# A change to a kernel

A Trainium2 kernel in raw Bass. Each change is traced through the code before it is run; then its result is given, and at the end why.

## The inputs

From the reference program:

~~~python
kernel_name = 'mk_adaln_attn_ffn_d1_seqx_r8_1ab20b'
~~~

The reference program's inputs, by name, type and shape:

~~~text
x: float32 [128, 32, 256]
itok_B_1_198: int32 [128]
itok_B_0_6: int32 [128]
L0_cond_weights: float32 [200, 32, 32]
L0_attn_W_qkv: float32 [768, 256]
L0_attn_W_out: float32 [256, 256]
L0_cond2_W: float32 [256, 256]
L0_cond2_A: float32 [8, 16, 256]
L0_cond2_Bm: float32 [8, 256, 16]
L0_cond2_scalings: float32 [8]
L0_ffn_w_gate: float32 [256, 1024]
L0_ffn_w_up: float32 [256, 1024]
L0_ffn_w_down: float32 [1024, 256]
~~~

## The kernel

This version passes the check below. Parts that the changes do not touch are left out, as marked.

~~~python
from contextlib import ExitStack
import concourse.bass as bass
from concourse import mybir
F32 = mybir.dt.float32
F32R = mybir.dt.float32r
BF16 = mybir.dt.bfloat16
I32 = mybir.dt.int32
U32 = mybir.dt.uint32
ALU = mybir.AluOpType
ACT = mybir.ActivationFunctionType
P = 128
ATTN_EPS = 1e-09
def adaln_attn_ffn(
    nc: bass.Bass,
    x_rows: bass.AP,
    x_cols: bass.AP,
    cond_idx: bass.AP,
    first_idx: bass.AP,
    adapter_idx: bass.AP,
    cond_w: bass.AP,
    w_qkv: bass.AP,
    w_out: bass.AP,
# ... lines 23 to 31 left out
):
    ROWS, T = x_rows.shape
    B = cond_idx.shape[0]
    S = cond_w.shape[0]
    C = ROWS // B
    NT = 512
    TILES = ROWS // NT
    KH = T // P
    GRP = NT // P
    BPG = P // C
    BPT = NT // C
    MEMB = w_gate.shape[1]
    QB = w_gate.shape[2] // P
    NB = QB * MEMB
    HEAD_SCALE = 16 ** -0.5
    assert KH == 2 and MEMB == 4 and QB == 2 and lora_b.shape[0] == P and B == P
    BANK = {"cond0": 0, "cond1": 1, "k0": 0, "q0": 1, "k1": 0, "q1": 1, "v0": 0, "v1": 1,
            "out0": 0, "out1": 1, "xa": 1, "ada0": 0, "ada1": 1}
    BANK_FIRST = {"cond0": 0, "cond1": 1, "k0": 2, "v0": 3, "q0": 4, "k1": 5, "v1": 6, "q1": 7,
                  "out0": 0, "out1": 1, "xa": 2, "ada0": 0, "ada1": 1}
    BANK_AHEAD = {"cond0": 0, "cond1": 1, "k0": 2, "q0": 4, "k1": 5, "q1": 3, "v0": 6, "v1": 7,
                  "out0": 0, "out1": 1, "xa": 1, "ada0": 0, "ada1": 1}
    BANK_NEXT = {"cond0": 0, "cond1": 1, "k0": 4, "q0": 5, "k1": 3, "q1": 4, "v0": 0, "v1": 1,
                 "out0": 0, "out1": 1, "xa": 1, "ada0": 0, "ada1": 1}
    def table(t):
        return {0: BANK_FIRST, AHEAD: BANK_AHEAD, NEXT: BANK_NEXT}.get(t, BANK)
    PHI = ["k0", "q0", "k1", "q1"]
    def is_first(t):
        return t == 0
    def halves(h):
        return slice(0, KH) if h is None else slice(h, h + 1)
    def through(h):
        return KH if h is None else h + 1
    def count(h):
        return KH if h is None else 1
    AHEAD, NEXT = 1, 2
    CUT = 2
    WIN = 0.375
    def columns(c):
        return slice(0, NT) if c is None else slice(NT // CUT * c, NT // CUT * (c + 1))
    ctx = ExitStack()
    with ctx:
        def sb(name, shape, dt=F32):
            return ctx.enter_context(nc.sbuf_tensor(name, shape, dt))
        def banks(name):
            return ctx.enter_context(nc.psum_tensor(name, [P, 4, NT], F32))
        def sem(name):
            return ctx.enter_context(nc.semaphore(name))
# ... lines 80 to 86 left out
        early = sb("early", [P, 2 * KH * 4 * T], F32R)
        qkv_hi, qkv_lo = (early[:, KH * 3 * T * n:KH * 3 * T * (n + 1)].rearrange("p (h n) -> p h n", h=KH) for n in range(2))
        wo_hi, wo_lo = (early[:, KH * T * n:KH * T * (n + 1)].rearrange("p (h n) -> p h n", h=KH) for n in (6, 7))
        wa_hi, wa_lo = (sb(f"wa_{s}", [P, KH, T], F32R) for s in ("hi", "lo"))
# ... lines 91 to 99 left out
        def sparse_pair(i, m):
            own = late if (i, m) == (TILES - 1, 0) else sparse
            return own[:, 0], own[:, 1]
# ... lines 103 to 117 left out
        xcol = sb("xcol", [P, KH, NT])
        xc_hi, xc_lo = (sb(f"xc_{s}", [P, KH, NT], F32R) for s in ("hi", "lo"))
        x1_hi, x1_lo = xc_hi, xc_lo
        guess = sb("guess", [P, KH, NT])
        phi_own = sb("phi", [P, KH, 2, NT])
# ... lines 123 to 129 left out
        def cond_split(t):
            if t in (AHEAD, NEXT):
                own = slice(KH * (t - AHEAD), KH * (t - AHEAD + 1))
                return sparse[:, 0, own], sparse[:, 1, own]
            return xc_hi, xc_lo
        def top(t):
            return tops[:, t % 2]
        def bottom(t):
            return bottoms[:, t % 2]
        last_wd = top(TILES).rearrange("p h n -> p (h n)").rearrange("p (j n) -> p j n", j=MEMB)
        def phi(t):
            return phi_ahead if t == AHEAD else phi_own
        def expo(t, s):
            return mag[:, 0, s] if t == AHEAD else mag[:, 1, s - 2] if t == NEXT and s >= 2 else guess[:, s % 2]
        def expo_pair(t, d):
            return mag[:, 0, 2 * d:2 * (d + 1)] if t == AHEAD else mag[:, 1, 0:2] if t == NEXT and d == 1 else guess[:]
        first_cond = silu[:, 0, 0:GRP * C].rearrange("p (g d) -> p g d", g=GRP)
        bdiag_next = silu[:, 1].rearrange("p (g d) -> p g d", g=GRP)
        def blocks(t):
            return bdiag_next if t == NEXT else bdiag
        def blocks_in(t):
            return (bdiag_next_in, 16 * BPG) if t == NEXT else (bdiag_in, 16 * BPG * (t if t == AHEAD else t - 1))
        phi_ahead = sb("phi_ahead", [P, KH, 2, NT])
        beats = phi_ahead[:, 0].bitcast(BF16).rearrange("p a (b n) -> p a b n", n=NT)
        inner = sb("inner", [P, 2, NT], BF16)
        wins = sb("wins", [P, NT], BF16)
        carry = sb("carry", [P, NT])
        idle = sb("idle", [P, NT], BF16)
        lmask = sb("lmask", [P, B])
        REST = B - 2 * BPT
        gathered = y[0:BPT].rearrange("p h n -> p (h n)")
        gathered_rest = xcol[0:REST].rearrange("p h n -> p (h n)")
        xrow_ahead = x1[:].rearrange("p h n -> p (h n)").rearrange("p (g t) -> p g t", g=GRP)
        def rows(t):
            return xrow_ahead if t == AHEAD else xrow[:]
        w_sel = nc.dram_tensor("w_sel", (B, C * C), F32).ap()
        low_ps, high_ps = banks("low_ps"), banks("high_ps")
        front_ps, gate_ps = low_ps[:, 0:2], low_ps[:, 2:4]
        up_ps, down_ps = high_ps[:, 0:2], high_ps[:, 2:4]
        all_ps = [front_ps, gate_ps, up_ps, down_ps]
        first_ps = [low_ps, high_ps]
        warm_ps = high_ps[:, BPG - 1, GRP * C:]
        def first_blocks_ps(h):
            return first_ps[h][:, :, 0:GRP * C].rearrange("p b (g d) -> p b g d", g=GRP)
        def by_block(v, h):
            return v[:, h].rearrange("p (g b d) -> p b g d", g=GRP, b=BPG)
        def front_bank(t, name):
            n = table(t)[name]
            return all_ps[n // 2][:, n % 2]
        def front_banks(t, *names):
            a, b = table(t)[names[0]], table(t)[names[-1]]
            assert a // 2 == b // 2 and b - a == len(names) - 1
            return all_ps[a // 2][:, a % 2:b % 2 + 1]
        idle_ready = sem("idle_ready")
        idx_in = sem("idx_in")
        first_idx_in = sem("first_idx_in")
        first_rows_made = sem("first_rows_made")
        first_xrow_in = sem("first_xrow_in")
        first_cond_in = [sem(f"first_cond_in{g}") for g in range(GRP)]
        gather_ahead_in, gather_in = sem("gather_ahead_in"), sem("gather_in")
        gather_out, ahead_out = sem("gather_out"), sem("ahead_out")
        bdiag_zero = sem("bdiag_zero")
        tables_in = sem("tables_in")
        qkv_in, wo_in, wproj_in, gate_in, up_in, wd_in = (
            sem(f"{n}_in") for n in ("qkv", "wo", "wproj", "gate", "up", "wd"))
        w_hi_ready = sem("w_hi_ready")
        w_ready = sem("w_ready")
        tables_ready = sem("tables_ready")
        mask_ready = sem("mask_ready")
        xrow_in, xrow_ahead_in, bdiag_in, bdiag_next_in, xcol_in = (
            sem(f"{n}_in") for n in ("xrow", "xrow_ahead", "bdiag", "bdiag_next", "xcol"))
        cond_made, phi_in_made, v_made, out_made, xa_made, ada_made = (
            sem(f"{n}_made") for n in ("cond", "phi_in", "v", "out", "xa_product", "ada"))
        cond_freed, v_freed, x1_made, xa_freed, ada_freed = (
            sem(n) for n in ("cond_freed", "v_freed", "x1_made", "xa_freed", "ada_freed"))
        phi_parts = sem("phi_parts")
        phi_made = sem("phi_made")
        xc_hi_made, at_hi_made, x1_hi_made, xa_hi_made, h2_hi_made = (
            sem(f"{n}_hi_made") for n in ("xc", "at", "x1", "xa", "h2"))
        k_summed, kv_summed, bottom_made, top_made, slip_made, rough_made = (
            sem(n) for n in ("k_summed", "kv_summed", "bottom_made", "top_made", "slip_made", "rough_made"))
        ln_made, guess_made, at_made = sem("ln_made"), sem("guess_made"), sem("at_made")
        at_ready, x1_ready, xa_ready = sem("at_ready"), sem("x1_ready"), sem("xa_ready")
        gu_made = sem("gu_made")
        silu_made = sem("silu_made")
        hid_made = sem("hid_made")
        mag_made = sem("mag_made")
        sel_step = sem("sel_step")
        sparse_made = sem("sparse_made")
        sparse_hi_made = sem("sparse_hi_made")
        sparse_ready = sem("sparse_ready")
        down_made = sem("down_made")
        y_made = sem("y_made")
        y_begun = sem("y_begun")
        y_stored = sem("y_stored")
        x1_stored = sem("x1_stored")
        last_stored = sem("last_stored")
        last_wd_in = sem("last_wd_in")
        SPLITS = [
            (raw_qkv[:, 0], qkv_hi[:, 0], qkv_lo[:, 0], qkv_in, 16),
            (raw_qkv[:, 1], qkv_hi[:, 1], qkv_lo[:, 1], qkv_in, 16),
            (raw_wo, wo_hi, wo_lo, wo_in, 16),
            (raw_wa, wa_hi[:], wa_lo[:], wproj_in, 48),
# ... lines 233 to 241 left out
        QKV_SPLIT, OUT_SPLIT, PROJ_SPLIT, GATE_UP_SPLIT, ALL_SPLIT = 2, 3, 6, (8, 10), len(SPLITS)
        def made(t, name):
            if name in PHI:
                return phi_in_made, 4 * t + PHI.index(name) + 1
            if name == "xa":
                return xa_made, t + 1
            return {"cond": cond_made, "v": v_made, "out": out_made, "ada": ada_made}[name[:-1]], KH * t + int(name[-1]) + 1
        def freed(t, name):
            if name in PHI:
                return phi_parts, 4 * t + PHI.index(name) + 1
            if name == "xa":
                return xa_freed, t + 1
            return {"cond": cond_freed, "v": v_freed, "out": x1_made, "ada": ada_freed}[name[:-1]], KH * t + int(name[-1]) + 1
        def rows_in(t):
            return (xrow_ahead_in, 16) if t == AHEAD else (xrow_in, 16 * (t if t > AHEAD else t + 1))
        block = ctx.enter_context(nc.Block())
        @block.sync
        def _(sp):
            xrow_v = x_rows.rearrange("(n g p) t -> n p g t", g=GRP, p=P)
            xcol_v = x_cols.rearrange("(h p) (n r) -> n p h r", p=P, r=NT)
            wsel_v = w_sel.rearrange("(n g j) (c d) -> n j c g d", g=GRP, j=BPG, c=C)
            y_v = y_cols.rearrange("(h p) (n r) -> n p h r", p=P, r=NT)
            def load_first_xrow():
                sp.dma_start(xrow[:, 0:GRP // 2], xrow_v[0][:, 0:GRP // 2]).then_inc(first_xrow_in, 16)
                sp.dma_start(xrow[:, GRP // 2:], xrow_v[0][:, GRP // 2:]).then_inc(xrow_in, 16)
            def load_xrow(t):
                if t > AHEAD:
                    sp.wait_ge(*made(0 if t == NEXT else t - 1, "cond1"))
                sp.dma_start(rows(t), xrow_v[t]).then_inc(rows_in(t)[0], 16)
            def load_last_group():
                g = GRP - 1
                sp.wait_ge(first_idx_in, 16)
                for j in range(BPG):
                    own = slice(C * j, C * (j + 1))
                    at = sp.value_load(fidx[C * j:C * j + 1, g:g + 1], min_val=0, max_val=S - 1)
                    sp.dma_start(first_cond[own, g], cond_w[bass.ds(at, 1)].rearrange("s (c d) -> (s c) d", d=C)
                                 ).then_inc(first_cond_in[g], 16)
            def load_bdiag(t):
                if t > NEXT:
                    sp.wait_ge(*made(AHEAD if t == NEXT + 1 else t - 1, "cond1"))
                else:
                    sp.wait_ge(bdiag_zero, t)
                for j in range(BPG):
                    own = slice(C * j, C * (j + 1))
                    sp.dma_start(blocks(t)[own, :, own], wsel_v[t, j]).then_inc(blocks_in(t)[0], 16)
            def load_xcol(t):
                if not is_first(t):
                    sp.wait_ge(*freed(t - 1, "out1"))
                sp.dma_start(xcol[:], xcol_v[t]).then_inc(xcol_in, 16)
            def store_x1(t):
                sp.wait_ge(*freed(t, "out1"))
                sp.dma_start(y_v[t], x1[:]).then_inc(x1_stored, 16)
            sp.dma_start(fidx[:], first_idx).then_inc(first_idx_in, 16)
# ... lines 295 to 337 left out
        def _(pool):
# ... lines 339 to 358 left out
            def add_to_x1(i):
                pool.wait_ge(x1_stored, 16 * (i + 1))
                pool.wait_ge(y_made, KH * (i + 1))
                nc.gpsimd.dma_start(y_v[i], y[:], accum_op=ALU.add).then_inc(y_stored, 16)
            add_to_x1(0)
            for i in range(1, TILES - 1):
                add_to_x1(i)
        @block.tensor
        def _(pe):
            def split_product(ps, terms, start=True, stop=True):
                for n, (w_hi, w_lo, v_hi, v_lo) in enumerate(terms):
                    nc.tensor.matmul(ps, w_hi, v_lo, start=start and n == 0, stop=False)
                    nc.tensor.matmul(ps, w_lo, v_hi, start=False, stop=False)
                    last = nc.tensor.matmul(ps, w_hi, v_hi, start=False, stop=stop and n == len(terms) - 1)
                return last
            def keep_warm(ps, n, emptied=None):
                pe.wait_ge(idle_ready, 1)
                if emptied is not None:
                    pe.wait_ge(*emptied)
                for _ in range(n):
                    nc.tensor.matmul(ps, idle[:, 0:P], idle[:, GRP * C:], start=True, stop=True)
            def cond(t):
                pe.wait_ge(*rows_in(t))
                pe.wait_ge(*blocks_in(t))
                for h in range(KH):
                    pe.wait_ge(*(freed(t - 1, f"cond{h}") if t <= NEXT else freed(t - 2, f"ada{h}")))
                    for g in range(GRP):
                        last = nc.tensor.matmul(front_bank(t, f"cond{h}")[:, P * g:P * (g + 1)],
                                                rows(t)[:, g, P * h:P * (h + 1)], blocks(t)[:, g, :], start=True, stop=True)
                    last.then_inc(cond_made, 1)
            def first_cond_group(g):
                if g == 0:
                    pe.wait_ge(first_xrow_in, 16)
                if g == GRP // 2:
                    pe.wait_ge(*rows_in(0))
                pe.wait_ge(first_cond_in[g], 16 * BPG if g == GRP - 1 else 16)
                for h in range(KH):
                    for j in range(BPG):
                        own = slice(C * j, C * (j + 1))
                        last = nc.tensor.matmul(first_ps[h][:, j, C * g:C * (g + 1)],
                                                xrow[own, g, P * h:P * (h + 1)], first_cond[own, g],
                                                start=True, stop=True)
                    if g == GRP - 1:
                        last.then_inc(cond_made, 1)
            BANK_BEFORE = {"k0": "cond0", "q0": "cond1", "k1": "k0", "q1": "q0", "v0": "k1", "v1": "q1"}
            BANK_BEFORE_AHEAD = {"k0": "k0", "q0": "q0", "k1": "k1", "q1": "v0", "v0": "v1", "v1": "q1"}
            BANK_BEFORE_NEXT = {"k0": (AHEAD, "q0"), "q0": (AHEAD, "k1"), "k1": (AHEAD, "q1"), "q1": (NEXT, "k0"),
                                "v0": (0, "ada0"), "v1": (0, "ada1")}
            def project(t, name):
                col = T * "qkv".index(name[0]) + P * int(name[1])
                if is_first(t):
                    if name == "k0":
                        pe.wait_ge(w_ready, QKV_SPLIT)
                elif t == AHEAD:
                    pe.wait_ge(*freed(t - 1, BANK_BEFORE_AHEAD[name]))
                elif t == NEXT:
                    pe.wait_ge(*freed(*BANK_BEFORE_NEXT[name]))
                else:
                    pe.wait_ge(*freed(t, BANK_BEFORE[name]))
                for k in range(KH):
                    if name == "k0":
                        pe.wait_ge(*freed(t, f"cond{k}"))
                    hi, lo = cond_split(t)
                    last = split_product(front_bank(t, name), [
                        (qkv_hi[:, k, col:col + P], qkv_lo[:, k, col:col + P], hi[:, k], lo[:, k])],
                        start=k == 0, stop=k == KH - 1)
                last.then_inc(made(t, name)[0], 1)
            def out_proj(t):
                if is_first(t):
                    pe.wait_ge(w_ready, OUT_SPLIT)
                for k in range(KH):
                    pe.wait_ge(at_ready, KH * t + k + 1)
                    for h in range(KH):
                        if k == 0 and t == 0:
                            pe.wait_ge(*freed(NEXT, f"cond{h}"))
                        elif k == 0 and t == TILES - 1:
                            pe.wait_ge(*freed(t - 1, f"ada{h}"))
                        elif k == 0:
                            pe.wait_ge(*freed(t + 1, f"v{h}"))
                        last = split_product(front_bank(t, f"out{h}"), [
                            (wo_hi[:, k, P * h:P * (h + 1)], wo_lo[:, k, P * h:P * (h + 1)], xc_hi[:, k], xc_lo[:, k])],
                            start=k == 0, stop=k == KH - 1)
                        if k == KH - 1:
                            last.then_inc(out_made, 1)
            def lora_in(t):
                if is_first(t):
                    pe.wait_ge(w_ready, PROJ_SPLIT)
                    pe.wait_ge(*freed(t + 1, "k0"))
                for k in range(KH):
                    pe.wait_ge(x1_ready, KH * t + k + 1)
                    last = split_product(front_bank(t, "xa"), [(la_hi[:, k], la_lo[:, k], x1_hi[:, k], x1_lo[:, k])],
                                         start=k == 0, stop=k == KH - 1)
                last.then_inc(xa_made, 1)
            def adapted(t):
                def from_x1(h):
                    cols = slice(P * h, P * (h + 1))
                    split_product(front_bank(t, f"ada{h}"), [
                        (wa_hi[:, k, cols], wa_lo[:, k, cols], x1_hi[:, k], x1_lo[:, k]) for k in range(KH)], stop=False)
                def from_adapter(h):
                    cols = slice(P * h, P * (h + 1))
                    split_product(front_bank(t, f"ada{h}"), [(lb_hi[:, cols], lb_lo[:, cols], xa_hi[:], xa_lo[:])],
                                  start=False).then_inc(ada_made, 1)
                from_x1(0)
                if is_first(t):
                    from_x1(1)
                pe.wait_ge(xa_ready, t + 1)
                from_adapter(0)
                if not is_first(t):
                    from_x1(1)
                from_adapter(1)
            def gate_up(i, b):
                m, j = divmod(b, MEMB)
                cols = slice(P * m, P * (m + 1))
                if is_first(i) and b == 0:
                    pe.wait_ge(*freed(NEXT, "q1"))
                if is_first(i) and j == 0:
                    pe.wait_ge(w_ready, GATE_UP_SPLIT[m])
                def gate(ks):
                    return split_product(gate_ps[:, b % 2], [
                        (gate_hi[:, k, j, cols], gate_lo[:, k, j, cols], h2_hi[:, k], h2_lo[:, k])
                        for k in ks], start=ks[0] == 0, stop=ks[-1] == KH - 1)
                def up(ks):
                    return split_product(up_ps[:, b % 2], [
                        (up_hi[:, k, j, cols], up_lo[:, k, j, cols], h2_hi[:, k], h2_lo[:, k])
                        for k in ks], start=ks[0] == 0, stop=ks[-1] == KH - 1)
                if b == 0:
                    pe.wait_ge(*freed(i, "ada0"))
                if not (is_first(i) and b < 2):
                    pe.wait_ge(silu_made, NB * i + b - 1)
                if b == 0:
                    gate([0])
                else:
                    gate([0, 1]).then_inc(gu_made, 1)
                if not (is_first(i) and b < 2):
                    pe.wait_ge(hid_made, NB * i + b - 1)
                if b == 0:
                    up([0])
                    pe.wait_ge(*freed(i, "ada1"))
                    gate([1]).then_inc(gu_made, 1)
                    up([1]).then_inc(gu_made, 1)
                else:
                    up([0, 1]).then_inc(gu_made, 1)
            def down(i, m):
                if is_first(i) and m == 0:
                    pe.wait_ge(w_ready, ALL_SPLIT)
                    pe.wait_ge(*freed(AHEAD, "v1"))
                if m == 0 and not is_first(i) and i < TILES - 1:
                    pe.wait_ge(y_made, KH * i)
                bank = front_ps if i == TILES - 1 else down_ps
                for j in range(MEMB):
                    pe.wait_ge(sparse_ready, NB * i + MEMB * m + j + 1)
                    for h in range(KH):
                        last = member(i, m, h, j, bank, start=(m == 0 and j == 0), stop=(m == QB - 1 and j == MEMB - 1))
                    last.then_inc(down_made, 1)
            def member(i, m, h, j, bank, start, stop):
                out = slice(P * h, P * (h + 1))
                sparse_hi, sparse_lo = sparse_pair(i, m)
                return split_product(bank[:, h], [
                    (wd_hi[:, m, j, out], wd_lo[:, m, j, out], sparse_hi[:, j], sparse_lo[:, j])],
                    start=start, stop=stop)
            def last_down(i, c):
# ... lines 520 to 522 left out
                bank = down_ps if c == 1 else front_ps
                cols = columns(c)
                for j in range(MEMB):
                    pe.wait_ge(sparse_made, NB * i + MEMB * (QB - 1 + c) + j + 1)
                    for h in range(KH):
                        last = nc.tensor.matmul(bank[:, h, cols], last_wd[:, j, P * h:P * (h + 1)],
                                                hid[:, QB - 1, j, cols], start=c == 1 and j == 0, stop=j == MEMB - 1)
                        if j == MEMB - 1:
                            last.then_inc(down_made, 1)
            def step_1():
                cond(3)
                gate_up(1, 1)
                gate_up(1, 2)
                project(3, "k0")
                project(3, "q0")
                down(0, 0)
# ... lines 539 to 594 left out
            def step(i):
                t, u = i + 1, i + 2
                cond(u)
                gate_up(i, 0)
                project(u, "k0")
                project(u, "q0")
                gate_up(i, 1)
# ... lines 602 to 644 left out
            def head():
# ... lines 646 to 649 left out
                first_cond_group(3)
                project(0, "k0")
                project(0, "v0")
                project(0, "q0")
                project(0, "k1")
                project(0, "v1")
                cond(1)
                project(0, "q1")
                project(1, "k0")
                project(1, "q0")
                cond(2)
                project(1, "k1")
                project(1, "q1")
                project(1, "v0")
                out_proj(0)
                project(1, "v1")
                project(2, "k0")
                lora_in(0)
                project(2, "q0")
                adapted(0)
                project(2, "k1")
                project(2, "q1")
                project(2, "v0")
                project(2, "v1")
                gate_up(0, 0)
                gate_up(0, 1)
                gate_up(0, 2)
                gate_up(0, 3)
                gate_up(0, 4)
                out_proj(1)
                gate_up(0, 5)
                gate_up(0, 6)
                lora_in(1)
                gate_up(0, 7)
                adapted(1)
                gate_up(1, 0)
            head()
            step_1()
            step_2()
            step_3()
            for i in range(4, TILES - 2):
                step(i)
            late_step(TILES - 2)
            last_step()
        @block.scalar
        def _(act):
            def exp_ln_set():
                nc.scalar.preload_act_table_set("natural_log_exp_and_others")
            def silu_set():
                nc.scalar.preload_act_table_set("silu_and_others")
            def split_weight(n):
                raw, hi, _, arrived, count = SPLITS[n]
                act.wait_ge(arrived, count)
                nc.scalar.copy(hi, raw).then_inc(w_hi_ready, 1)
            def cond_hi(t):
                for h in range(KH):
                    act.wait_ge(*made(t, f"cond{h}"))
                    if t > NEXT and h == 0:
                        act.wait_ge(*made(t - 2, "ada1"))
                    if is_first(t):
                        nc.scalar.copy(by_block(xc_hi, h), first_blocks_ps(h)).then_inc(xc_hi_made, 1)
                    else:
                        nc.scalar.copy(cond_split(t)[0][:, h], front_bank(t, f"cond{h}")).then_inc(xc_hi_made, 1)
            def phi_terms(t, s):
                ps = front_bank(t, PHI[s])
                act.wait_ge(*made(t, PHI[s]))
                if s >= 2 and t not in (AHEAD, NEXT):
                    act.wait_ge(phi_made, 4 * t + s - 1)
                if s == 0 and t > NEXT:
                    act.wait_ge(at_made, KH * t)
                    act.wait_ge(top_made, KH * t)
                if s == 0 and t == NEXT:
                    act.wait_ge(at_made, KH)
                if s == 2 and t == NEXT:
                    act.wait_ge(w_ready, PROJ_SPLIT)
                if t == AHEAD:
                    act.wait_ge(w_ready, OUT_SPLIT if s == PHI.index("q1") else QKV_SPLIT)
                nc.scalar.activation(expo(t, s), ps, ACT.Exp)
                nc.scalar.activation(phi(t)[:, s // 2, s % 2], ps, ACT.Relu).then_inc(phi_parts, 1)
            def guess_inverse(t, d=None):
                part = halves(d)
                if is_first(t):
                    act.wait_ge(tables_ready, 3)
                act.wait_ge(bottom_made, KH * t + through(d))
                act.wait_ge(phi_made, 4 * (t + 1) if t != AHEAD else 4 * NEXT + 2)
                nc.scalar.activation(guess[:, part], bottom(t)[:, part], ACT.Ln, bias=eps[:]).then_inc(ln_made, count(d))
                act.wait_ge(ln_made, KH * t + through(d))
                nc.scalar.activation(guess[:, part], guess[:, part], ACT.Exp, scale=-1.0).then_inc(guess_made, count(d))
            def attn_hi(t, d):
                act.wait_ge(at_made, KH * t + d + 1)
                if is_first(t):
                    act.wait_ge(*made(t, "q1"))
                elif NEXT <= t < TILES - 1:
                    act.wait_ge(*made(t + 1, "v1"))
                else:
                    act.wait_ge(*made(t - 1, "ada1"))
                nc.scalar.copy(xc_hi[:, d], top(t)[:, d]).then_inc(at_hi_made, 1)
            def x1_hi_part(t, h):
                act.wait_ge(*freed(t, f"out{h}"))
                nc.scalar.copy(x1_hi[:, h], x1[:, h]).then_inc(x1_hi_made, 1)
            def xa_hi_part(t):
                act.wait_ge(*freed(t, "xa"))
                nc.scalar.copy(xa_hi[:], xa[:]).then_inc(xa_hi_made, 1)
            def h2_hi_part(t, h):
                act.wait_ge(*made(t, f"ada{h}"))
                if not is_first(t):
                    act.wait_ge(gu_made, 2 * NB * t)
                nc.scalar.copy(h2_hi[:, h], front_bank(t, f"ada{h}")).then_inc(h2_hi_made, 1)
            def silu_gate(i, b):
                act.wait_ge(gu_made, 2 * (NB * i + b) + 1)
                if not (is_first(i) and b < 2):
                    act.wait_ge(hid_made, NB * i + b - 1)
                nc.scalar.activation(silu[:, b % 2], gate_ps[:, b % 2], ACT.Silu).then_inc(silu_made, 1)
            def magnitude(i, b):
                m, j = divmod(b, MEMB)
                act.wait_ge(hid_made, NB * i + b + 1)
                if is_first(i) and b < MEMB + 2:
                    act.wait_ge(phi_made, 4 * AHEAD + b // 2 * 2 + 2 if b < MEMB else 4 * (NEXT + 1))
                if is_first(i) and b >= MEMB + 2:
                    act.wait_ge(w_ready, ALL_SPLIT - 1)
                nc.scalar.activation(mag[:, m, j], hid[:, m, j], ACT.Abs).then_inc(mag_made, 1)
            def sparse_hi_part(i, m, a):
                pair = slice(2 * a, 2 * (a + 1))
                act.wait_ge(sparse_made, NB * i + MEMB * m + 2 * (a + 1))
                if is_first(i) and m == 0:
                    act.wait_ge(*made(AHEAD + a, "v1"))
                elif (i, m) == (TILES - 1, 0):
                    act.wait_ge(*made(i, "out1"))
                else:
                    act.wait_ge(down_made, NB * i + MEMB * (m - 1) + 2 * (a + 1))
                sparse_hi = sparse_pair(i, m)[0]
                nc.scalar.copy(sparse_hi[:, pair], hid[:, m, pair]).then_inc(sparse_hi_made, 1)
            def down_out(i):
                act.wait_ge(down_made, NB * (i + 1))
                if not is_first(i):
                    act.wait_ge(y_stored, 16 * i)
                for h in range(KH):
                    nc.scalar.copy(y[:, h], down_ps[:, h]).then_inc(y_made, 1)
            def step_1():
                cond_hi(3)
# ... lines 790 to 1049 left out
                magnitude(0, 0)
                attn_hi(1, 1)
                split_weight(9)
                silu_gate(0, 2)
                split_weight(10)
                silu_gate(0, 3)
                magnitude(0, 1)
                magnitude(0, 2)
                magnitude(0, 3)
                silu_gate(0, 4)
                x1_hi_part(1, 0)
                x1_hi_part(1, 1)
                magnitude(0, 4)
                silu_gate(0, 5)
                silu_gate(0, 6)
                split_weight(11)
                xa_hi_part(1)
                magnitude(0, 5)
                magnitude(0, 6)
                h2_hi_part(1, 0)
                sparse_hi_part(0, 0, 0)
                silu_gate(0, 7)
                h2_hi_part(1, 1)
                sparse_hi_part(0, 0, 1)
            head()
            step_1()
            step_2()
            step_3()
            for i in range(4, TILES - 2):
                step(i)
            late_step(TILES - 2)
            last_step()
        @block.vector
        def _(dve):
            def f32(ap):
                return ap.bitcast(F32)
            def split_weight(n):
                raw, hi, lo, _, _ = SPLITS[n]
                dve.wait_ge(w_hi_ready, n + 1)
                nc.vector.tensor_tensor(lo, raw, f32(hi), ALU.subtract).then_inc(w_ready, 1)
            def cond_lo(t, h=None):
                part = halves(h)
                dve.wait_ge(xc_hi_made, KH * t + through(h))
                names = [f"cond{n}" for n in range(KH)][part]
                hi, lo = cond_split(t)
                if is_first(t):
                    nc.vector.tensor_tensor(by_block(lo, h), first_blocks_ps(h), f32(by_block(hi, h)),
                                            ALU.subtract).then_inc(cond_freed, 1)
                    return
                nc.vector.tensor_tensor(lo[:, part], front_banks(t, *names), f32(hi[:, part]),
                                        ALU.subtract).then_inc(cond_freed, count(h))
            def phi_sum(t, s):
                dve.wait_ge(phi_parts, 4 * t + s + 1)
                own = phi(t)[:, s // 2, s % 2]
                nc.vector.scalar_tensor_tensor(own, expo(t, s), 1.0, own, ALU.min, ALU.add).then_inc(phi_made, 1)
            def phi_sums(t, d):
                dve.wait_ge(phi_parts, 4 * t + 2 * (d + 1))
                own = phi(t)[:, d]
                nc.vector.scalar_tensor_tensor(own, expo_pair(t, d), 1.0, own, ALU.min, ALU.add).then_inc(phi_made, 2)
            def k_scan(t, d):
                if is_first(t):
                    dve.wait_ge(tables_ready, 3)
                dve.wait_ge(phi_made, 4 * t + 2 * d + 1)
                nc.vector.tensor_tensor_scan(bottom(t)[:, d], carry[:], phi(t)[:, d, 0], 0.0,
                                             ALU.mult, ALU.add).then_inc(k_summed, 1)
            def kv_product(t, h=None):
                part = halves(h)
                dve.wait_ge(phi_made, 4 * t + 2 * through(h) - 1)
                names = [f"v{n}" for n in range(KH)][part]
                for name in names:
                    dve.wait_ge(*made(t, name))
                nc.vector.tensor_tensor(top(t)[:, part], phi(t)[:, part, 0], front_banks(t, *names),
                                        ALU.mult).then_inc(v_freed, count(h))
            def kv_scan(t, d):
                dve.wait_ge(*freed(t, f"v{d}"))
                nc.vector.tensor_tensor_scan(top(t)[:, d], carry[:], top(t)[:, d], 0.0,
                                             ALU.mult, ALU.add).then_inc(kv_summed, 1)
            def ratio_terms(t, h=None):
                part = halves(h)
                dve.wait_ge(phi_made, 4 * t + 2 * through(h))
                dve.wait_ge(k_summed, KH * t + through(h))
                nc.vector.tensor_tensor(bottom(t)[:, part], phi(t)[:, part, 1], bottom(t)[:, part],
                                        ALU.mult).then_inc(bottom_made, count(h))
                dve.wait_ge(kv_summed, KH * t + through(h))
                nc.vector.tensor_tensor(top(t)[:, part], phi(t)[:, part, 1], top(t)[:, part],
                                        ALU.mult).then_inc(top_made, count(h))
            def ratio(t, h=None):
                part = halves(h)
                dve.wait_ge(guess_made, KH * t + through(h))
                nc.vector.scalar_tensor_tensor(bottom(t)[:, part], bottom(t)[:, part], ATTN_EPS, guess[:, part],
                                               ALU.add, ALU.mult).then_inc(slip_made, count(h))
                dve.wait_ge(top_made, KH * t + through(h))
                nc.vector.tensor_tensor(top(t)[:, part], top(t)[:, part], guess[:, part],
                                        ALU.mult).then_inc(rough_made, count(h))
                dve.wait_ge(slip_made, KH * t + through(h))
                dve.wait_ge(rough_made, KH * t + through(h))
                nc.vector.scalar_tensor_tensor(top(t)[:, part], bottom(t)[:, part], 2.0, top(t)[:, part],
                                               ALU.subtract, ALU.mult).then_inc(at_made, count(h))
            def attn_lo(t, h=None):
                part = halves(h)
                dve.wait_ge(at_hi_made, KH * t + through(h))
                nc.vector.tensor_tensor(xc_lo[:, part], top(t)[:, part], f32(xc_hi[:, part]),
                                        ALU.subtract).then_inc(at_ready, count(h))
            def residual(t, h=None):
                part = halves(h)
                dve.wait_ge(xcol_in, 16 * (t + 1))
                if not is_first(t):
                    dve.wait_ge(x1_stored, 16 * t)
                names = [f"out{n}" for n in range(KH)][part]
                for name in names:
                    dve.wait_ge(*made(t, name))
                nc.vector.scalar_tensor_tensor(x1[:, part], front_banks(t, *names), -HEAD_SCALE, xcol[:, part],
                                               ALU.mult, ALU.add).then_inc(x1_made, count(h))
            def x1_lo_part(t, h=None):
                part = halves(h)
                dve.wait_ge(x1_hi_made, KH * t + through(h))
                nc.vector.tensor_tensor(x1_lo[:, part], x1[:, part], f32(x1_hi[:, part]),
                                        ALU.subtract).then_inc(x1_ready, count(h))
            def mask_lora(t):
                if is_first(t):
                    dve.wait_ge(mask_ready, 1)
                dve.wait_ge(*made(t, "xa"))
                own = lmask[:, bass.ds(t * BPT, BPT)].unsqueeze(2).to_broadcast([P, BPT, C])
                nc.vector.tensor_tensor(xa[:].rearrange("p (b l) -> p b l", l=C),
                                        front_bank(t, "xa").rearrange("p (b l) -> p b l", l=C),
                                        own, ALU.mult).then_inc(xa_freed, 1)
            def xa_lo_part(t):
                dve.wait_ge(xa_hi_made, t + 1)
                nc.vector.tensor_tensor(xa_lo[:], xa[:], f32(xa_hi[:]), ALU.subtract).then_inc(xa_ready, 1)
            def h2_lo_part(t, h=None):
                part = halves(h)
                dve.wait_ge(h2_hi_made, KH * t + through(h))
                names = [f"ada{n}" for n in range(KH)][part]
                nc.vector.tensor_tensor(h2_lo[:, part], front_banks(t, *names), f32(h2_hi[:, part]),
                                        ALU.subtract).then_inc(ada_freed, count(h))
            def hidden(i, b):
                m, j = divmod(b, MEMB)
                if not is_first(i) and j % 2 == 0:
                    dve.wait_ge(sparse_ready, NB * (i - 1) + MEMB * m + j + 2)
                if is_first(i) and j == 0:
                    dve.wait_ge(w_ready, GATE_UP_SPLIT[1] - 1 + m)
                dve.wait_ge(silu_made, NB * i + b + 1)
                dve.wait_ge(gu_made, 2 * (NB * i + b) + 2)
                nc.vector.tensor_tensor(hid[:, m, j], silu[:, b % 2], up_ps[:, b % 2], ALU.mult).then_inc(hid_made, 1)
            SEL = 8
            def select_base(i, m, c):
                return SEL * (QB * i + m + (c or 0))
            def select_compare(i, m, c=None):
                dve.wait_ge(mag_made, NB * i + MEMB * (m + 1))
                if not c and not (is_first(i) and m == 0):
                    dve.wait_ge(sparse_made, NB * i + MEMB * m)
                cols = columns(c)
                pairs = mag[:, m].rearrange("p (a b) n -> p a b n", b=2)
                nc.vector.tensor_tensor(inner[:, :, cols], pairs[:, :, 0, cols], pairs[:, :, 1, cols],
                                        ALU.is_ge).then_inc(sel_step, 1)
                nc.vector.tensor_tensor(beats[:, 0, :, cols], mag[:, m, 0:2, cols], mag[:, m, 2:4, cols],
                                        ALU.is_ge).then_inc(sel_step, 1)
                nc.vector.tensor_tensor(beats[:, 1, :, cols], mag[:, m, 0:2, cols], mag[:, m, 3:1:-1, cols],
                                        ALU.is_ge).then_inc(sel_step, 1)
            def select_count(i, m, c=None):
                base = select_base(i, m, c)
                cols = columns(c)
                dve.wait_ge(sel_step, base + 3)
                nc.vector.tensor_tensor(beats[:, 0, :, cols], beats[:, 0, :, cols], beats[:, 1, :, cols],
                                        ALU.add).then_inc(sel_step, 1)
                dve.wait_ge(sel_step, base + 4)
                nc.vector.tensor_tensor(wins[:, cols], beats[:, 0, 0, cols], beats[:, 0, 1, cols],
                                        ALU.add).then_inc(sel_step, 1)
                dve.wait_ge(sel_step, base + 5)
                nc.vector.tensor_scalar(wins[:, cols], wins[:, cols], WIN, None, ALU.mult).then_inc(sel_step, 1)
            def select_rank(i, m, c=None):
                cols = columns(c)
                both = wins[:, cols].unsqueeze(1).to_broadcast([P, 2, cols.stop - cols.start])
                dve.wait_ge(sel_step, select_base(i, m, c) + 6)
                nc.vector.tensor_tensor(beats[:, 0, :, cols], both, inner[:, :, cols], ALU.add).then_inc(sel_step, 1)
                nc.vector.tensor_tensor(beats[:, 1, :, cols], both, inner[:, :, cols], ALU.subtract).then_inc(sel_step, 1)
            def select_keep(i, m, c=None):
                cols = columns(c)
                dve.wait_ge(sel_step, select_base(i, m, c) + 8)
                for j, (rank, bound, op) in enumerate([
                        (beats[:, 0, 0, cols], 1.25, ALU.is_ge), (beats[:, 1, 0, cols], 0.25, ALU.is_ge),
                        (beats[:, 1, 1, cols], 0.25, ALU.is_le), (beats[:, 0, 1, cols], 1.25, ALU.is_le)]):
                    nc.vector.scalar_tensor_tensor(hid[:, m, j, cols], rank, bound, hid[:, m, j, cols],
                                                   op, ALU.mult).then_inc(sparse_made, 1)
            def sparse_lo_part(i, m, a):
                pair = slice(2 * a, 2 * (a + 1))
                dve.wait_ge(sparse_hi_made, 2 * (QB * i + m) + a + 1)
                sparse_hi, sparse_lo = sparse_pair(i, m)
                nc.vector.tensor_tensor(sparse_lo[:, pair], hid[:, m, pair],
                                        f32(sparse_hi[:, pair]), ALU.subtract).then_inc(sparse_ready, 2)
            def last_result(i, c):
                cols, other = columns(c), columns(1)
# ... lines 1242 to 1465 left out
            def idle_operand():
                nc.vector.memset(idle[:], 0.0).then_inc(idle_ready, 1)
            def first_rows():
                dve.wait_ge(first_idx_in, 16)
                nc.vector.scalar_tensor_tensor(frow[:], fidx[:, 0:GRP - 1], float(C), fidx[:, GRP:].to_broadcast([P, GRP - 1]),
                                               ALU.mult, ALU.add).then_inc(first_rows_made, 1)
            def adapter_masks():
                dve.wait_ge(tables_in, 48)
                nc.vector.tensor_scalar(lmask[:], aidx[:], lid[:], lscale[:], ALU.is_equal,
                                        ALU.mult).then_inc(mask_ready, 1)
# ... lines 1476 to 1563 left out
def kernel(**inputs):
# ... lines 1565 to 1569 left out
    B, C, T = x.shape
    rows = x.reshape(B * C, T)
    NA, RANK, _ = g["L0_cond2_A"].shape
    S = g["L0_cond_weights"].shape[0]
    GATE = g["L0_ffn_w_gate"].shape
    def members(w):
        return w.reshape(GATE[0], GATE[1] // 4, 4).transpose(0, 2, 1)
    arrays = {
# ... lines 1578 to 1580 left out
        "first_idx": _np.concatenate(
            [_np.repeat(g["itok_B_1_198"][:512 // C].reshape(-1, 128 // C).T, C, axis=0),
             _np.tile(_np.arange(C, dtype=_np.int32), 128 // C).reshape(128, 1)], axis=1),
# ... lines 1584 to 1598 left out
    args = [nc.dram_tensor(k, v.shape, mybir.dt.from_np(v.dtype), kind="ExternalInput").ap()
            for k, v in arrays.items()]
    args.append(nc.dram_tensor("out_y", (T, B * C), F32, kind="ExternalOutput").ap())
# ... lines 1602 to 1605 left out
~~~

## The check

Each version is built for the chip and then run in the instruction-level simulator with its race detector on. The run must end, and the outputs must be finite and agree with the reference within bounds. A version can fail by a data race, a semaphore race, a deadlock, NaN or inf, wrong values, a read of memory that it has not written, or a refusal by the build. The simulator fills memory that was never written with NaN and refuses most reads of bytes that still belong to an earlier tile.

## Change 1, to the kernel above

~~~diff
--- before.py
+++ after.py
@@ -180,7 +180,9 @@
             a, b = table(t)[names[0]], table(t)[names[-1]]
             assert a // 2 == b // 2 and b - a == len(names) - 1
             return all_ps[a // 2][:, a % 2:b % 2 + 1]
+        LOWER, UPPER = slice(0, BPG // 2), slice(BPG // 2, BPG)
         idle_ready = sem("idle_ready")
+        first_part_made, first_bank_read = sem("first_part_made"), sem("first_bank_read")
         idx_in = sem("idx_in")
         first_idx_in = sem("first_idx_in")
         first_rows_made = sem("first_rows_made")
@@ -415,6 +417,18 @@
                     pe.wait_ge(*freed(*BANK_BEFORE_NEXT[name]))
                 else:
                     pe.wait_ge(*freed(t, BANK_BEFORE[name]))
+                if is_first(t) and name == "k0":
+                    ps, cols = front_bank(t, name), slice(col, col + P)
+                    pe.wait_ge(first_bank_read, 1)
+                    for k in range(KH):
+                        pe.wait_ge(xc_hi_made, k + 1)
+                        nc.tensor.matmul(ps, qkv_lo[:, k, cols], xc_hi[:, k], start=k == 0, stop=False)
+                        nc.tensor.matmul(ps, qkv_hi[:, k, cols], xc_hi[:, k], start=False, stop=False)
+                    for k in range(KH):
+                        pe.wait_ge(*freed(t, f"cond{k}"))
+                        last = nc.tensor.matmul(ps, qkv_hi[:, k, cols], xc_lo[:, k], start=False, stop=k == KH - 1)
+                    last.then_inc(made(t, name)[0], 1)
+                    return
                 for k in range(KH):
                     if name == "k0":
                         pe.wait_ge(*freed(t, f"cond{k}"))
@@ -706,7 +720,10 @@
                     act.wait_ge(*made(t, f"cond{h}"))
                     if t > NEXT and h == 0:
                         act.wait_ge(*made(t - 2, "ada1"))
-                    if is_first(t):
+                    if is_first(t) and h == 0:
+                        nc.scalar.copy(by_block(xc_hi, h)[:, UPPER], first_blocks_ps(h)[:, UPPER]).then_inc(first_part_made, 1)
+                        nc.scalar.copy(by_block(xc_hi, h)[:, LOWER], first_blocks_ps(h)[:, LOWER]).then_inc(xc_hi_made, 1)
+                    elif is_first(t):
                         nc.scalar.copy(by_block(xc_hi, h), first_blocks_ps(h)).then_inc(xc_hi_made, 1)
                     else:
                         nc.scalar.copy(cond_split(t)[0][:, h], front_bank(t, f"cond{h}")).then_inc(xc_hi_made, 1)
@@ -1089,6 +1106,14 @@
                 nc.vector.tensor_tensor(lo, raw, f32(hi), ALU.subtract).then_inc(w_ready, 1)
             def cond_lo(t, h=None):
                 part = halves(h)
+                if is_first(t) and h == 0:
+                    dve.wait_ge(first_part_made, 1)
+                    nc.vector.tensor_tensor(by_block(xc_lo, h)[:, UPPER], first_blocks_ps(h)[:, UPPER],
+                                            f32(by_block(xc_hi, h)[:, UPPER]), ALU.subtract).then_inc(first_bank_read, 1)
+                    dve.wait_ge(xc_hi_made, 1)
+                    nc.vector.tensor_tensor(by_block(xc_lo, h)[:, LOWER], first_blocks_ps(h)[:, LOWER],
+                                            f32(by_block(xc_hi, h)[:, LOWER]), ALU.subtract).then_inc(cond_freed, 1)
+                    return
                 dve.wait_ge(xc_hi_made, KH * t + through(h))
                 names = [f"cond{n}" for n in range(KH)][part]
                 hi, lo = cond_split(t)
~~~

### Trace

**Step 1. The hunks.**
- Hunk 1 adds `LOWER`, `UPPER` (slices over the block index) and two semaphores, `first_part_made` and `first_bank_read`.
- Hunk 2 gives `project(0, "k0")` its own matmul order. It touches `front_bank(0, "k0")`, `qkv_hi/lo`, `xc_hi/lo`, `xc_hi_made`, `cond_freed` and `phi_in_made`.
- Hunk 3 splits ACT's first copy for h=0 into two. It reads `low_ps` and writes `xc_hi[:, 0]`.
- Hunk 4 splits DVE's first subtract for h=0 into two. It reads `low_ps` and `xc_hi[:, 0]` and writes `xc_lo[:, 0]`.

**Step 2. Shapes and banks.** `first_blocks_ps(h)` takes all four banks of a `[P, 4, NT]` tensor and `by_block` splits 512 columns as `(g b d)` with b=BPG, so the shapes match only for BPG=4, giving C=32, GRP=4. Then LOWER is 0:2 and UPPER is 2:4. For h=0 the PSUM slices are `low_ps` banks 2,3 and banks 0,1, columns 0:128 of each. The SBUF slices are [128,2,4,32]: UPPER covers columns 128g+64 to 128g+127, LOWER covers 128g to 128g+63. Together they cover all 512 columns once, with no overlap. `BANK_FIRST["k0"]` is 2, so `all_ps[1][:, 0]`, which is `low_ps` bank 2. That bank lies in UPPER.

**Step 3. Can k0 overwrite bank 2 before its readers finish?** The first k0 matmul has start=True and writes all 512 columns of bank 2. The readers of bank 2 are ACT's UPPER copy and DVE's UPPER subtract. PE waits `first_bank_read >= 1`, incremented on completion of DVE's UPPER subtract. That subtract waited `first_part_made >= 1`, incremented by ACT's UPPER copy. Both readers are therefore complete, one directly and one through DVE.

**Step 4. Are there bank conflicts in the new overlaps?** While DVE reads banks 2,3 (UPPER), ACT may read banks 0,1 (LOWER). While PE writes bank 2, DVE may read banks 0,1, and ACT may read `high_ps` for h=1. Later DVE reads `high_ps` for h=1 while PE is still in `low_ps` bank 2. The Trainium skill's PSUM page puts a collision on the same bank and quadrant; each pair here has different banks. DVE and ACT both on banks 0,1 would need DVE's LOWER to run with ACT's LOWER, but `dve.wait_ge(xc_hi_made, 1)` separates them. For h=1, DVE waits `xc_hi_made >= 2`, after ACT's read.

**Step 5. Does PE read a complete `xc_hi[:, 0]`?** `xc_hi_made >= 1` covers LOWER by its own increment. UPPER is covered by `first_bank_read`, hence `first_part_made`. For k=1 the wait is `xc_hi_made >= 2`, which ACT's unchanged whole h=1 copy increments. ACT writes LOWER of `xc_hi` while DVE reads UPPER: interleaved pieces of 256 bytes, disjoint by the columns of step 2. No byte is shared.

**Step 6. Does PE read a complete `xc_lo`?** The third set of matmuls waits `cond_freed >= 1`, incremented after DVE's LOWER write, and `first_bank_read` was already met for the UPPER write. For k=1 it waits `cond_freed >= 2`, the h=1 subtract. Nothing of `xc_lo` is read before these waits.

**Step 7. Semaphore counts.** For t=0, `xc_hi_made` gets 1 (LOWER) plus 1 (h=1), in total 2 as `KH * t + through(h)` expects for t=1. `cond_freed` gets 1 plus 1, again 2. The new semaphores get one increment each from one engine and are waited at 1. k0 still increments `phi_in_made` once, on its last matmul, before `return`; value 1 is what `made(0, "k0")` names. No threshold can be met by another increment.

**Step 8. The product.** The old terms per k were hi·lo, lo·hi and hi·hi. The new ones are `qkv_lo·xc_hi`, `qkv_hi·xc_hi`, then `qkv_hi·xc_lo`, for k=0 and 1: the same six. start is True only on the first matmul; stop is True only on the sixth. `cols = slice(col, col + P)` has the same width of 128. No other matmul is issued by PE between the six, as they stand in one function, so no other start clears bank 2. Only the fp32 summation order changes. The weights are covered by `pe.wait_ge(w_ready, QKV_SPLIT)`, which remains above the new branch.

**Step 9. What relied on k0's removed waits?** For t=0 the later projects do not wait on banks. `project(0, "v0")` uses bank 3, UPPER, already freed. q0, k1, v1 and q1 use banks 4 to 7, `high_ps`, whose readers end with `cond_freed = 2`. The new k0 waits for 2 before its last matmul, so these stay behind it in PE's queue. `cond(1)` writes banks 0 and 1: bank 0 needs DVE's and ACT's LOWER reads, both before `cond_freed = 1`; bank 1 likewise. The waits in `cond` also remain.

**Step 10. Later writes to xc.** `attn_hi(0, d)` overwrites `xc_hi` after `made(0, "q1")`, i.e. after PE passed k0's waits, so DVE's two subtract reads are behind it. `attn_lo` follows `at_hi_made`. The h=0 LOWER and UPPER pieces are both ordered through PE.

**Step 11. Deadlock?** The chain is PE's cond group 3, ACT UPPER, DVE UPPER, PE. ACT LOWER follows ACT UPPER without a new wait. No link waits on k0. k0's old wait already needed the h=0 subtract, so `first_bank_read` comes no later than before. The DVE and ACT call lists at the head are left out. However, the old `is_first` branch increments by 1 and indexes with `h`, so it was called with a numeric h, and h=0 reaches the new branch.

**Step 12. Operands.** ACT copies PSUM fp32 to SBUF F32R; DVE takes one PSUM and one SBUF input, as the skill's PSUM page permits. Slicing keeps 4 dims; `f32` keeps the element size. `LOWER, UPPER` are defined after `BPG` and before the engine blocks. Two more semaphores on roughly eighty printed ones remain below the 256 on the core, of which some are reserved.

**Step 13. Weighing.** No fault was found. The riskiest new access is k0's start matmul into `low_ps` bank 2 while banks 0,1 are still being read by DVE; `pe.wait_ge(first_bank_read, 1)` closes it, together with `dve.wait_ge(first_part_made, 1)`. The next is PE's read of `xc_hi` UPPER, closed by the same chain. The forecast is that the version passes.

Verdict before the run: it passes the check (chance of passing: 90 in 100).

### Result

The version passed the check. It also gave the right result on a Trainium2 chip.

## Why change 1 passed

A near version failed with a data race:

~~~text
PsumBankConflict: PSUM bank conflict (core 0): PE WRITE(low_ps) and the earlier DVE READ(low_ps) both use PSUM bank 2, partitions 0-31, and nothing orders them: the earlier instruction is DVE instruction #6 and engine PE is only synchronized with DVE instructions through #5.
Prior Instruction I-3331 : DVE TensorTensor wait:S[xc_hi_made]>=1 out=[dt.float32r@xc_lo_set:[[1024, 128], [32, 4], [128, 4], [1, 32]]] in=[dt.float32@low_ps_set:[[2048, 128], [512, 4], [1, 128]], dt.float32@xc_hi_set:[[1024, 128], [32, 4], [128, 4], [1, 32]]] op=AluOpType.subtract  update:S[cond_freed]++1
[cut]
~~~

From that version to this one:

~~~diff
--- before.py
+++ after.py
@@ -181,5 +181,7 @@
             assert a // 2 == b // 2 and b - a == len(names) - 1
             return all_ps[a // 2][:, a % 2:b % 2 + 1]
+        LOWER, UPPER = slice(0, BPG // 2), slice(BPG // 2, BPG)
         idle_ready = sem("idle_ready")
+        first_part_made, first_bank_read = sem("first_part_made"), sem("first_bank_read")
         idx_in = sem("idx_in")
         first_idx_in = sem("first_idx_in")
@@ -418,4 +420,5 @@
                 if is_first(t) and name == "k0":
                     ps, cols = front_bank(t, name), slice(col, col + P)
+                    pe.wait_ge(first_bank_read, 1)
                     for k in range(KH):
                         pe.wait_ge(xc_hi_made, k + 1)
@@ -718,5 +721,8 @@
                     if t > NEXT and h == 0:
                         act.wait_ge(*made(t - 2, "ada1"))
-                    if is_first(t):
+                    if is_first(t) and h == 0:
+                        nc.scalar.copy(by_block(xc_hi, h)[:, UPPER], first_blocks_ps(h)[:, UPPER]).then_inc(first_part_made, 1)
+                        nc.scalar.copy(by_block(xc_hi, h)[:, LOWER], first_blocks_ps(h)[:, LOWER]).then_inc(xc_hi_made, 1)
+                    elif is_first(t):
                         nc.scalar.copy(by_block(xc_hi, h), first_blocks_ps(h)).then_inc(xc_hi_made, 1)
                     else:
@@ -1101,4 +1107,12 @@
             def cond_lo(t, h=None):
                 part = halves(h)
+                if is_first(t) and h == 0:
+                    dve.wait_ge(first_part_made, 1)
+                    nc.vector.tensor_tensor(by_block(xc_lo, h)[:, UPPER], first_blocks_ps(h)[:, UPPER],
+                                            f32(by_block(xc_hi, h)[:, UPPER]), ALU.subtract).then_inc(first_bank_read, 1)
+                    dve.wait_ge(xc_hi_made, 1)
+                    nc.vector.tensor_tensor(by_block(xc_lo, h)[:, LOWER], first_blocks_ps(h)[:, LOWER],
+                                            f32(by_block(xc_hi, h)[:, LOWER]), ALU.subtract).then_inc(cond_freed, 1)
+                    return
                 dve.wait_ge(xc_hi_made, KH * t + through(h))
                 names = [f"cond{n}" for n in range(KH)][part]
~~~

The reordered `project(0, "k0")` starts with high-half products, so its first `start=True` matmul no longer waits for `cond_freed`. It writes `front_bank(0, "k0")`, which `BANK_FIRST` places in bank 2 of `low_ps`, one of the banks that hold the first conditioning product. That bank must have lost both its readers first.

`pe.wait_ge(first_bank_read, 1)` ensures this. DVE raises the semaphore from its subtract over `UPPER`, banks 2 and 3, and that subtract waited `first_part_made`, raised by ACT's copy of the same banks. The `LOWER` reads touch only banks 0 and 1, so they may overlap k0. Both `xc_lo` halves are complete before PE reads them, because the `xc_lo` products still wait on `cond_freed`.

The near version had no such wait. One ACT copy raised `xc_hi_made`, which released PE and DVE together. The message shows DVE's subtract waiting on `xc_hi_made>=1`, reading all four banks (`[512, 4]`) and updating `cond_freed`. It was DVE #6, while PE was synchronized only through #5, and both used bank 2. The message does not print PE's instruction; it is likely k0's first matmul.

The deciding rule, that different engines' accesses to one bank and quadrant need an order, comes from the message and the Trainium skill's PSUM page.

The trace in hindsight. The forecast was right. Step 3 decided it, with the bank split of step 2: bank 2 lies in `UPPER`, and both its readers precede `first_bank_read`. The near message's shapes, four banks of 128 columns and pieces of 32, confirm the sizes inferred in step 2. Step 11 rested on left-out call lists and inferred a numeric `h` from the old branch. The simulator pass settles that doubt for the checked run: the new semaphore is raised and the run ends. The correct chip result is reported separately.

To carry over. When a matmul is moved ahead of the wait that freed its PSUM bank, check that another wait covers every earlier reader of that exact bank; a semaphore saying that the SBUF copy is ready does not cover a second engine still reading the bank.
